# feed_up: second gate pass reloads through a twelve-slot ring made of the finished input buffer and the integer ring

A Trainium2 kernel in raw Bass, reviewed for correctness before it was run.

## The reference

~~~python
import numpy as np
import jax
import jax.numpy as jnp
def _softmax(x, axis=-1):
    return jax.nn.softmax(x, axis=axis)
def _gelu(x):
    return jax.nn.gelu(x, approximate=True)
def _silu(x):
    return jax.nn.silu(x)
def _sigmoid(x):
    return jax.nn.sigmoid(x)
def _layernorm(x, axis=-1, eps=1e-05):
    m = jnp.mean(x, axis=axis, keepdims=True)
    v = jnp.var(x, axis=axis, keepdims=True)
    return (x - m) / jnp.sqrt(v + eps)
def _scatter_add(tgt, idx, src, axis=0):
    return tgt.at[idx].add(src)
def _segment_sum(src, seg, n):
    return jax.ops.segment_sum(src, seg, n)
kernel_name = 'mk_xattn_ffn_d1_seqx_r2_7045af'
def setup_inputs(seed: int=0):
    np.random.seed(seed)
    _w = jnp.asarray
    def _rec_inputs():
        import jax
        import jax.numpy as jnp
        _rk = jax.random.key(seed)
        x = -0.0003929 + 0.9999 * jax.random.normal(jax.random.fold_in(_rk, 1), (4, 2048, 512), jnp.float32)
        _lenS = 2048 - jax.random.randint(jax.random.fold_in(_rk, 7), (4,), 0, max(1, 2048 // 4) + 1, jnp.int32)
        _lenS2 = 154 - jax.random.randint(jax.random.fold_in(_rk, 8), (4,), 0, max(1, 154 // 4) + 1, jnp.int32)
        _ctx_1024P = jax.random.normal(jax.random.fold_in(_rk, 11), (4, 16, 512), jnp.float32)
        _ctx_1024c = jax.random.dirichlet(jax.random.fold_in(_rk, 511), 0.3 * jnp.ones((16,), jnp.float32), (4, 154))
        _ctx_1024t = jnp.einsum('bsk,bkd->bsd', _ctx_1024c, _ctx_1024P)
        _ctx_1024t = _ctx_1024t * jax.lax.rsqrt(jnp.mean(jnp.square(_ctx_1024t)) + 1e-12) * 0.953939
        ctx_1024 = -0.000514642 + 1.00011 * (_ctx_1024t + 0.3 * jax.random.normal(jax.random.fold_in(_rk, 611), (4, 154, 512), jnp.float32))
        itok_BxS_0_511 = jax.random.randint(jax.random.fold_in(_rk, 12), (4, 2048), 0, 256, jnp.int32)
        return (x, ctx_1024, itok_BxS_0_511)
    x, ctx_1024, itok_BxS_0_511 = _rec_inputs()
    def _L0_xattn_setup():
        import jax, jax.numpy as jnp
        import numpy as np
        Q_DIM = 512
        KV_DIM = 512
        D_ATTN = 512
        N_HEADS = 16
        HDIM = D_ATTN // N_HEADS
        LOOKBACK = 3
        KW = LOOKBACK + 1
        SCALE = HDIM ** (-0.5)
        B, LQ, LKV = (4, 2048, 256)
        def _split_heads(x):
            b, l, _ = x.shape
            return x.reshape(b, l, N_HEADS, HDIM).transpose(0, 2, 1, 3)
        key = jax.random.key(seed)
        ks = jax.random.split(key, 6)
        q = jax.random.normal(ks[0], (B, LQ, Q_DIM), dtype=jnp.float32)
        kv_src = jax.random.normal(ks[1], (B, LKV, KV_DIM), dtype=jnp.float32)
        seg_id = jnp.sort(jax.random.randint(ks[2], (B, LQ), 0, LKV), axis=-1)
        Wq = jax.random.normal(ks[3], (D_ATTN, Q_DIM), dtype=jnp.float32) * Q_DIM ** (-0.5)
        Wkv = jax.random.normal(ks[4], (2 * D_ATTN, KV_DIM), dtype=jnp.float32) * KV_DIM ** (-0.5)
        Wo = jax.random.normal(ks[5], (Q_DIM, D_ATTN), dtype=jnp.float32) * D_ATTN ** (-0.5)
        return {'q': q, 'kv_src': kv_src, 'seg_id': seg_id, 'Wq': Wq, 'Wkv': Wkv, 'Wo': Wo}
    _L0_xattn_all = _L0_xattn_setup()
    _L0_xattn_in = {k: v for k, v in _L0_xattn_all.items() if k in ('Wq', 'Wkv', 'Wo')}
    del _L0_xattn_all
    def _L0_ffn_setup():
        import jax, jax.numpy as jnp
        import numpy as np
        BLOCK = 32
        W_BITS = 4
        ACT_BITS = 16
        def act_qdq(x):
            qmax = 2.0 ** (ACT_BITS - 1) - 1.0
            scale = jnp.maximum(jnp.max(jnp.abs(x)) / qmax, 1e-12)
            return jnp.clip(jnp.round(x / scale), -qmax - 1.0, qmax) * scale
        def fixed_qdq_u16(x):
            scale = 1.0 / 65536.0
            return jnp.clip(jnp.round(x / scale), 0.0, 65535.0) * scale
        def lpbq_dequant(w):
            O, I = w.shape
            qmax = 2.0 ** (W_BITS - 1) - 1.0
            wb = w.reshape(O, I // BLOCK, BLOCK)
            s = jnp.maximum(jnp.max(jnp.abs(wb), axis=-1, keepdims=True) / qmax, 1e-12)
            wq = jnp.clip(jnp.round(wb / s), -qmax - 1.0, qmax) * s
            return wq.reshape(O, I)
        key = jax.random.key(seed)
        k1, k2, k3, k4 = jax.random.split(key, 4)
        B, S, H, I = (2, 2048, 512, 1536)
        x = jax.random.normal(k1, (B, S, H), jnp.float32)
        w_gate = jax.random.normal(k2, (I, H), jnp.float32) * 0.02
        w_up = jax.random.normal(k3, (I, H), jnp.float32) * 0.02
        w_down = jax.random.normal(k4, (H, I), jnp.float32) * 0.02
        return {'x': x, 'w_gate': w_gate, 'w_up': w_up, 'w_down': w_down}
    _L0_ffn_all = _L0_ffn_setup()
    _L0_ffn_in = {k: v for k, v in _L0_ffn_all.items() if k in ('w_gate', 'w_up', 'w_down')}
    del _L0_ffn_all
    return {'x': x, 'ctx_1024': ctx_1024, 'itok_BxS_0_511': itok_BxS_0_511, 'L0_xattn_Wq': _L0_xattn_in['Wq'], 'L0_xattn_Wkv': _L0_xattn_in['Wkv'], 'L0_xattn_Wo': _L0_xattn_in['Wo'], 'L0_ffn_w_gate': _L0_ffn_in['w_gate'], 'L0_ffn_w_up': _L0_ffn_in['w_up'], 'L0_ffn_w_down': _L0_ffn_in['w_down']}
def reference(x, ctx_1024, itok_BxS_0_511, L0_xattn_Wq, L0_xattn_Wkv, L0_xattn_Wo, L0_ffn_w_gate, L0_ffn_w_up, L0_ffn_w_down):
    import jax
    import jax.numpy as jnp
    def _L0_xattn_ref(q, kv_src, seg_id, Wq, Wkv, Wo):
        import jax, jax.numpy as jnp
        import numpy as np
        Q_DIM = 512
        KV_DIM = 512
        D_ATTN = 512
        N_HEADS = 16
        HDIM = D_ATTN // N_HEADS
        LOOKBACK = 3
        KW = LOOKBACK + 1
        SCALE = HDIM ** (-0.5)
        B, LQ, LKV = (4, 2048, 256)
        def _split_heads(x):
            b, l, _ = x.shape
            return x.reshape(b, l, N_HEADS, HDIM).transpose(0, 2, 1, 3)
        b, lq, _ = q.shape
        lkv = kv_src.shape[1]
        qh = _split_heads(q @ Wq.T)
        kv = kv_src @ Wkv.T
        k, v = jnp.split(kv, 2, axis=-1)
        kh = _split_heads(k)
        vh = _split_heads(v)
        offsets = jnp.arange(KW)
        gather = seg_id[:, :, None] - offsets
        neg_mask = gather < 0
        gc = jnp.clip(gather, 0, lkv - 1)
        b_idx = jnp.arange(b)[:, None, None]
        k_sel = kh[b_idx, :, gc].transpose(0, 3, 1, 2, 4)
        v_sel = vh[b_idx, :, gc].transpose(0, 3, 1, 2, 4)
        scores = jnp.einsum('bhqd,bhqkd->bhqk', qh, k_sel) * SCALE
        neg_inf = jnp.finfo(scores.dtype).min
        scores = jnp.where(neg_mask[:, None, :, :], neg_inf, scores)
        probs = jax.nn.softmax(scores, axis=-1)
        out = jnp.einsum('bhqk,bhqkd->bhqd', probs, v_sel)
        out = out.transpose(0, 2, 1, 3).reshape(b, lq, D_ATTN)
        return out @ Wo.T
    def _L0_ffn_ref(x, w_gate, w_up, w_down):
        import jax, jax.numpy as jnp
        import numpy as np
        BLOCK = 32
        W_BITS = 4
        ACT_BITS = 16
        def act_qdq(x):
            qmax = 2.0 ** (ACT_BITS - 1) - 1.0
            scale = jnp.maximum(jnp.max(jnp.abs(x)) / qmax, 1e-12)
            return jnp.clip(jnp.round(x / scale), -qmax - 1.0, qmax) * scale
        def fixed_qdq_u16(x):
            scale = 1.0 / 65536.0
            return jnp.clip(jnp.round(x / scale), 0.0, 65535.0) * scale
        def lpbq_dequant(w):
            O, I = w.shape
            qmax = 2.0 ** (W_BITS - 1) - 1.0
            wb = w.reshape(O, I // BLOCK, BLOCK)
            s = jnp.maximum(jnp.max(jnp.abs(wb), axis=-1, keepdims=True) / qmax, 1e-12)
            wq = jnp.clip(jnp.round(wb / s), -qmax - 1.0, qmax) * s
            return wq.reshape(O, I)
        x = act_qdq(x)
        up = act_qdq(x @ lpbq_dequant(w_up).T)
        gate = act_qdq(x @ lpbq_dequant(w_gate).T)
        sig = fixed_qdq_u16(jax.nn.sigmoid(gate))
        gate = act_qdq(gate * sig)
        o = act_qdq(gate * up)
        return o @ lpbq_dequant(w_down).T
    x = x + _L0_xattn_ref(_layernorm(x, axis=-1), ctx_1024, itok_BxS_0_511, L0_xattn_Wq, L0_xattn_Wkv, L0_xattn_Wo)
    x = x + _L0_ffn_ref(_layernorm(x, axis=-1), L0_ffn_w_gate, L0_ffn_w_up, L0_ffn_w_down)
    return x
_drawn_inputs = setup_inputs
def setup_inputs(seed=0):
    import zlib
    import numpy as np
    out = dict(_drawn_inputs(seed))
    spreads = {}
    factors = {}
    for name, (base, spread) in spreads.items():
        noise = np.random.default_rng([zlib.crc32(name.encode()), seed]).standard_normal(out[name].shape)
        drawn = base * np.exp(spread * noise) if base else spread * noise
        out[name] = jnp.asarray(drawn.astype(out[name].dtype))
    for name, factor in factors.items():
        out[name] = (out[name] * factor).astype(out[name].dtype)
    return out
~~~

## The kernel before

This version passed the check below.

Parts that the change does not touch are left out, as marked.

~~~python
import itertools
from contextlib import ExitStack
import concourse.bass as bass
from concourse import mybir
F32 = mybir.dt.float32
F16 = mybir.dt.float16
I16 = mybir.dt.int16
U16 = mybir.dt.uint16
I32 = mybir.dt.int32
ALU = mybir.AluOpType
ACT = mybir.ActivationFunctionType
AX = mybir.AxisListType
PEAK = bass.bass_isa.ReduceOp.max
P = 128
D = 512
DC = D // P
H, HD = 16, 32
W = 4
F = 1536
FC = F // P
QB = 32
BLK = 512
SUB = BLK // P
EPS = 1e-5
QMAX = 32767.0
WMAX = 7.0
TINY = 1e-12
SPAN = 1024.0
KVSCALE = 2.0 ** -14
LOW = -3.0e38
UN = 4
UNITS = FC // UN
UE = UN * BLK
READY = 30
KEPT = 9
def need(eng, sem, value):
    if isinstance(value, int) and value <= 0:
        return
    eng.wait_ge(sem, value)
class Scope:
    def __init__(self, nc, tag):
# ... lines 42 to 50 left out
    def sb(self, name, shape, dt):
        return self.ctx.enter_context(self.nc.sbuf_tensor(f"{self.tag}_{name}", shape, dt))
    def ps(self, name, shape, dt=F32):
        return self.ctx.enter_context(self.nc.psum_tensor(f"{self.tag}_{name}", shape, dt))
    def sem(self, name):
        self.own.append(self.nc.alloc_semaphore(f"{self.tag}_{name}"))
        return self.own[-1]
    def sems(self, names):
        return {n: self.sem(n) for n in names.split()}
def chain(eng, sem):
    count = [0]
    def link(ins):
        count[0] += 1
        ins.then_inc(sem, 1)
        eng.wait_ge(sem, count[0])
    return link
def prepare(nc, keep, x, ctx_t, wkv_t, idx_t, wq_t, wo_t, gate_n, table, B, LKV):
    T = x.shape[0]
    NT = T // P
    PER = NT // B
    ROWS = LKV + 6
    R = B * LKV
    RT = (R + P - 1) // P
    NG = 2 * RT
    XG, XB = 4, 3
    HALF = FC * D // 2
    NBL = FC * D // QB
    HB = NBL // 2
# ... lines 79 to 85 left out
    with Scope(nc, "pr") as s:
# ... lines 87 to 111 left out
        def blocks(t, h):
            return t[:, h * HALF:(h + 1) * HALF].rearrange("p (n k) -> p n k", k=QB)
        def wide(t, h):
            return t[:, h * HB:(h + 1) * HB].unsqueeze(2).to_broadcast([P, HB, QB])
        def flat(t):
            return t.rearrange("p a b -> p (a b)")
        with nc.Block() as block:
# ... lines 119 to 136 left out
            def _(dve):
# ... lines 138 to 180 left out
                for h in range(2):
                    q = q16[:, :].rearrange("p (n k) -> p n k", k=QB)
                    link(nc.vector.tensor_tensor(q, blocks(nat, h), wide(rs, h), ALU.mult))
                    nc.vector.tensor_tensor(blocks(nat, h), q, wide(su, h), ALU.mult).then_inc(m["scaled"], 1)
                    dve.wait_ge(m["scaled"], h + 1)
                    statistics(6)
# ... lines 187 to 203 left out
                statistics(NT)
                dve.wait_ge(m["stat"], len(dve_tiles))
                for t in dve_tiles:
                    last = nc.vector.bn_aggr(mv[:, t, :], stats[:, t, :])
                link(last)
                dve.wait_ge(m["moment"], len(act_tiles))
                by8 = mv[:, :, 1].rearrange("p (a b) -> p a b", b=8)
                nc.vector.tensor_scalar(by8[:, :, 3:4], by8[:, :, 3:4], 1.0 / D, None, ALU.mult)
# ... lines 212 to 296 left out
            def _(pe):
# ... lines 298 to 320 left out
                for g in range(24):
                    part, r = g // 12, g % 12
                    pe.wait_ge(m["n_lo" if part else "n_hi"], r // 6 + 1)
                    need(pe, m["out"], g - 3)
                    src = (nlo if part else nhi)[:, :]
# ... lines 326 to 329 left out
def attention(nc, keep, x, table, x1_d, hT_d, B):
    T = x.shape[0]
    NT = T // P
    NP = NT // 2
    KR, XR = 6, 8
    with Scope(nc, "at") as s:
# ... lines 336 to 364 left out
        def tile(t):
            return 0 <= t < NT
        def ring(p):
            return slice(2 * (p % XR), 2 * (p % XR) + 2)
        with nc.Block() as block:
            @block.sync
            def _(sp):
                for s_ in slots:
                    p = s_ + 3
                    if pair(p):
                        if p >= XR:
                            sp.wait_ge(x1_out[p % XR], 16 * (p // XR))
                            sp.wait_ge(m["hn"], 2 * (p - XR) + 2)
                        sp.dma_start(xs[:, ring(p), :], x_v[p]).then_inc(x_in[p % XR], 16)
                    p = s_ - 4
                    if pair(p):
                        sp.wait_ge(m["x1"], 2 * p + 2)
                        sp.dma_start(x1_v[p], xs[:, ring(p), :]).then_inc(x1_out[p % XR], 16)
                    p = s_ - 5
                    if pair(p):
# ... lines 385 to 579 left out
            def _(pe):
                def project(out, hi, lo, w, slot):
                    todo = [(a, b, c) for c in range(DC) for a, b in ((hi, 0), (hi, 1), (lo, 0))]
                    for q, (a, b, c) in enumerate(todo):
                        mm = nc.tensor.matmul(out[:, :], a[:, slot, c, :], w[b][:, c, :],
                                              start=(q == 0), stop=(q == len(todo) - 1))
                    return mm
                def turn(out, a):
# ... lines 588 to 660 left out
def feed_gate(nc, keep, hT_d, hq_d, raw_d, NB, scale_d, mats):
    wt, g, al_ = keep["gate"], keep["g"], keep["alpha"]
    PAIRS = FC // 2
    NU = NB * UNITS
    HALF = FC * D // 2
    NBL = FC * D // QB
    HB = NBL // 2
    PIECES = 4
    PW = FC * D // PIECES
    LANE, STEP = 3, 18
    with Scope(nc, "ga") as s:
        hT_v = hT_d.rearrange("(b n) p d -> b p n d", n=SUB)
        hb = s.sb("hb", [P, 2, SUB, D], F32)
        hq = s.sb("hq", [P, 2, DC * BLK], I16)
        ah, al = (s.sb(n, [P, 2, SUB, DC, P], F16) for n in ("ah", "al"))
        raw = s.sb("raw", [P, UNITS, UE], F32)
        nat = s.sb("nat", [P, 2, HALF], F32)
        wp, rp, sp_ = (s.sb(n, [P, 2, PW], F32) for n in ("wp", "rp", "sp"))
        q16 = s.sb("q16", [P, PW], I16)
        peak, sc, rs, su = (s.sb(n, [P, NBL], F32) for n in ("peak", "sc", "rs", "su"))
        red, allm, unit = (s.sb(n, [P, 1], F32) for n in ("red_w", "all_w", "unit_w"))
        pp = [s.ps(f"pp{i}", [P, 2, BLK]) for i in range(4)]
        h_in, stored = [s.sem(f"h_in{i}") for i in range(2)], [s.sem(f"stored{i}") for i in range(UNITS)]
        hq_out = [s.sem(f"hq_out{i}") for i in range(2)]
        nat_in, piece_in = [s.sem(f"nat_in{i}") for i in range(2)], [s.sem(f"piece_in{i}") for i in range(2)]
        m = s.sems("h_red h_all dve scales hq ah al mm out peak w_peak w_red w_all w_scales w_sent w_q w_real w_hi w_lo")
        hpeak, peak_v, peak_p = whole_peak(nc, s, m, "h", keep["h_peak"][:, :])
        def kept(i, part, j):
            t = keep[mats[i][2]][part]
            return t[:, :, :].rearrange("p a b -> p (a b)")[:, j * PW:(j + 1) * PW]
        def lane(n):
            i, k = (n - LANE) // STEP, (n - LANE) % STEP
            return (i, k) if 0 <= i < 2 else (None, None)
        with nc.Block() as block:
            @block.sync
# ... lines 696 to 754 left out
            def _(dve):
# ... lines 756 to 793 left out
                def weight_low(i, j):
                    dve.wait_ge(m["w_hi"], 4 * i + j + 1)
                    nc.vector.tensor_tensor(kept(i, 1, j), wp[:, (4 * i + j) % 2, :], kept(i, 0, j), ALU.subtract).then_inc(m["w_lo"], 1)
                split(0)
                for n in range(NU):
# ... lines 799 to 818 left out
            def _(act):
# ... lines 820 to 822 left out
                    need(act, m["al"], b - 1)
                    need(act, hq_out[b % 2], 16 * (b // 2))
                    nc.scalar.activation(hq[:, b % 2, :], hb[:, b % 2].rearrange("p n d -> p (n d)"), ACT.Copy,
                                         scale=g[:, 1:2]).then_inc(m["hq"], 1)
                quantise(0)
                for n in range(NU):
                    b, q = n // UNITS, n % UNITS
                    i, k = lane(n)
                    if i is not None and k in (7, 9, 11, 13):
                        j = k // 2 - 3
                        act.wait_ge(m["w_real"], 4 * i + j + 1)
                        nc.scalar.activation(kept(i, 0, j), wp[:, (4 * i + j) % 2, :], ACT.Copy).then_inc(m["w_hi"], 1)
                    if q == 0 and b + 1 < NB:
                        quantise(b + 1)
                    for h in range(2):
                        act.wait_ge(m["mm"], 2 * n + h + 1)
                        if h == 0:
                            need(act, stored[q], 16 * b)
                        nc.scalar.activation(raw[:, q, h * 2 * BLK:(h + 1) * 2 * BLK],
                                             pp[(2 * n + h) % 4][:, :, :].rearrange("p a t -> p (a t)"), ACT.Copy).then_inc(m["out"], 1)
            @block.tensor
            def _(pe):
                for b in range(NB):
                    pe.wait_ge(m["al"], b + 1)
                    for pair in range(PAIRS):
                        k = b * PAIRS + pair
                        need(pe, m["out"], k - 3)
                        for h in range(2):
                            f = (2 * pair + h) * P
                            todo = [(w, a, c) for c in range(DC) for w, a in ((0, ah), (0, al), (1, ah))]
                            for q, (w, a, c) in enumerate(todo):
                                mm = nc.tensor.matmul(pp[k % 4][:, h, :], wt[w][:, c, f:f + P], a[:, b % 2, :, c, :],
                                                      start=(q == 0), stop=(q == len(todo) - 1))
                        mm.then_inc(m["mm"], 1)
def feed_up(nc, keep, raw, hq_d, up_d, NB, gate_d, gate_q):
    wt, g = keep["up"], keep["g"]
    PAIRS = FC // 2
    NU = NB * UNITS
    GR, QR = 4, 4
    AWAY = NU - KEPT
    SECOND = NU - READY // 2
    spare = [t[:, :, :].rearrange("p a b -> p (a b)").bitcast(I16).rearrange("p (r d) -> p r d", d=UE) for t in keep["gate"]]
    def first_units(n):
        return [u for u in range(NU) if 2 * (u // 3) + (u % 3 == 2) == n]
    def second_units(n):
        return [v for v in range(READY) if SECOND + v // 2 == n]
    def stored_first(r):
        return len(range(r, AWAY, QR))
    with Scope(nc, "up") as s:
        hq = s.sb("hq", [P, DC * BLK], I16)
        ah, al = (s.sb(n, [P, 2, SUB, DC, P], F16) for n in ("ah", "al"))
        gin, ring, more = s.sb("gin", [P, GR, UE], F32), s.sb("gq", [P, QR, UE], I16), s.sb("more", [P, KEPT - 6, UE], I16)
        sig, sq = s.sb("sig", [P, 2, UE], F32), s.sb("sq", [P, UE], U16)
        ab = s.sb("ab", [P, 2, UE], I16)
        pp = [s.ps(f"pp{i}", [P, 2, BLK]) for i in range(4)]
        h_in, stored = s.sem("h_in"), [s.sem(f"stored{i}") for i in range(UNITS)]
        gate_in = [s.sem(f"gate_in{i}") for i in range(GR)]
        gq_in, gq_out = [s.sem(f"gq_in{i}") for i in range(QR)], [s.sem(f"gq_out{i}") for i in range(QR)]
        kept_out = s.sem("kept_out")
        m = s.sems("g_red g_all p_red p_all u_red u_all dve scales ah al mm out peak gq_act gq_dve ab sig sq gpeak g2")
        gpk, gpk_v, gpk_p = whole_peak(nc, s, m, "g", keep["gate_peak"][:, :])
        ppk, ppk_v, ppk_p = whole_peak(nc, s, m, "p", keep["gated_peak"][:, :])
        upk, upk_v, upk_p = whole_peak(nc, s, m, "u", keep["up_peak"][:, :])
        def kept(j):
            return spare[j // 3][:, j % 3, :] if j < 6 else more[:, j - 6, :]
        def integers(u):
            return ring[:, u % QR, :] if u < AWAY else kept(u - AWAY)
        def again(v):
            return kept(v) if v < KEPT else ring[:, (v - KEPT) % QR, :]
        def have_gq(eng, u):
            if u % 3 == 0:
                eng.wait_ge(m["gq_act"], u // 3 + 1)
            else:
                eng.wait_ge(m["gq_dve"], u - u // 3)
        def gq_free(eng, u):
            if QR <= u < AWAY:
                eng.wait_ge(gq_out[u % QR], 16 * (u // QR))
                eng.wait_ge(m["sig"], u - QR + 1)
        def sig_free(eng, k):
            if k < NU + 2:
                need(eng, m["gpeak"], k - 1)
            else:
                eng.wait_ge(m["sq"], k - 1)
        def sq_free(eng, k):
            if k <= NU:
                need(eng, m["gpeak"], k)
            else:
                eng.wait_ge(m["g2"], k - NU)
        with nc.Block() as block:
            @block.sync
            def _(sp):
                def load_h(b):
                    if b < NB:
                        need(sp, m["al"], b)
                        sp.dma_start(hq[:, :], hq_d[b]).then_inc(h_in, 16)
                def load_gate(u):
                    if u < NU:
                        if u >= GR:
                            have_gq(sp, u - GR)
                            sp.wait_ge(m["ab"], u - GR + 1)
                        sp.dma_start(gin[:, u % GR, :], gate_d[u // UNITS, u % UNITS]).then_inc(gate_in[u % GR], 16)
                def store_gate(u):
                    if u < AWAY:
                        have_gq(sp, u)
                        sp.dma_start(gate_q[u], integers(u)).then_inc(gq_out[u % QR], 16)
                def load_again(w):
                    if w < READY - KEPT:
                        if w < QR:
                            sp.wait_ge(m["sig"], AWAY)
                        sp.wait_ge(gq_out[w % QR], 16 * (stored_first(w % QR) + w // QR))
                        sp.dma_start(ring[:, w % QR, :], gate_q[w]).then_inc(gq_in[w % QR], 16)
                def store_gated(v):
                    sp.wait_ge(m["g2"], v + 1)
                    if v < KEPT:
                        sp.dma_start(gate_q[AWAY + v], again(v)).then_inc(kept_out, 16)
                    else:
                        sp.dma_start(gate_q[v - KEPT], again(v)).then_inc(gq_out[(v - KEPT) % QR], 16)
                def store_raw(n):
                    sp.wait_ge(m["peak"], n + 1)
                    sp.dma_start(up_d[n // UNITS, n % UNITS], raw[:, n % UNITS, :]).then_inc(stored[n % UNITS], 16)
                load_h(0)
                for u in range(GR):
                    load_gate(u)
                for n in range(NU):
                    if n % UNITS == 0:
                        load_h(n // UNITS + 1)
                    for u in first_units(n):
                        load_gate(u + GR)
                        store_gate(u)
                    if n == SECOND:
                        for w in range(QR - 1):
                            load_again(w)
                    if n >= 1:
                        store_raw(n - 1)
                    for v in second_units(n - 1):
                        store_gated(v)
                    for v in [v for v in second_units(n - 1) if v >= KEPT]:
                        load_again(v - KEPT + QR - 1)
                store_raw(NU - 1)
                for v in second_units(NU - 1):
                    store_gated(v)
                for q in range(UNITS):
                    sp.wait_ge(stored[q], 16 * NB)
                sp.wait_ge(kept_out, 16 * KEPT)
                for r in range(QR):
                    sp.wait_ge(gq_out[r], 16 * (stored_first(r) + len(range(r, READY - KEPT, QR))))
            @block.gpsimd
            def _(pool):
                gpk_p(pool)
                ppk_p(pool)
                upk_p(pool)
            @block.vector
            def _(dve):
                link = chain(dve, m["dve"])
                gpk_v(dve)
                link(nc.vector.tensor_tensor(g[:, 3:4], g[:, 0:1], keep["alpha"][:, 5:6], ALU.mult))
                dve.wait_ge(m["g_all"], 1)
                quantiser(nc, link, g[:, 4:5], g[:, 5:6], gpk[:, :], g[:, 2:3])
                nc.vector.tensor_scalar(g[:, 6:7], g[:, 4:5], 1.0 / 65536.0, None, ALU.mult).then_inc(m["scales"], 1)
                dve.wait_ge(m["scales"], 1)
                def split(b):
                    dve.wait_ge(h_in, 16 * (b + 1))
                    need(dve, m["mm"], (b - 1) * PAIRS)
                    hi, lo = (t[:, b % 2].rearrange("p n c t -> p (n c t)") for t in (ah, al))
                    nc.vector.tensor_copy(hi, hq[:, :]).then_inc(m["ah"], 1)
                    dve.wait_ge(m["ah"], b + 1)
                    nc.vector.tensor_tensor(lo, hq[:, :], hi, ALU.subtract).then_inc(m["al"], 1)
                def gate_integers(u):
                    if 0 <= u < NU and u % 3:
                        dve.wait_ge(gate_in[u % GR], 16 * (u // GR + 1))
                        gq_free(dve, u)
                        nc.vector.tensor_scalar(integers(u), gin[:, u % GR, :], g[:, 5:6], None, ALU.mult).then_inc(m["gq_dve"], 1)
                def sigmoid_integer(k):
                    dve.wait_ge(m["sig"], k + 1)
                    sq_free(dve, k)
                    nc.vector.tensor_scalar(sq[:, :], sig[:, k % 2, :], 65536.0, 65535.0, ALU.mult, ALU.min).then_inc(m["sq"], 1)
                def first(u):
                    sigmoid_integer(u)
                    gate_integers(u + 2)
                    dve.wait_ge(m["ab"], u + 1)
                    dve.wait_ge(m["sq"], u + 1)
                    nc.vector.tensor_tensor_reduce(out=sig[:, u % 2, :], in0=ab[:, u % 2, :], in1=sq[:, :], scale=1.0,
                                                   scalar=0.0, op0=ALU.mult, op1=ALU.max,
                                                   accum_out=keep["gated_peak"][:, u:u + 1]).then_inc(m["gpeak"], 1)
                def second(v):
                    sigmoid_integer(NU + v)
                    dve.wait_ge(m["sq"], NU + v + 1)
                    nc.vector.scalar_tensor_tensor(out=again(v), in0=sq[:, :], scalar=g[:, 7:8], in1=again(v),
                                                   op0=ALU.mult, op1=ALU.mult).then_inc(m["g2"], 1)
                def up_peak(n):
# ... lines 1013 to 1017 left out
                for n in range(NU):
                    if n % UNITS == 1 and n // UNITS + 1 < NB:
                        split(n // UNITS + 1)
                    for u in first_units(n):
                        first(u)
                    if n == SECOND - 1:
                        dve.wait_ge(m["gpeak"], NU)
                        ppk_v(dve)
                    if n == SECOND:
                        dve.wait_ge(m["p_all"], 1)
                        quantiser(nc, link, g[:, 8:9], g[:, 7:8], ppk[:, :], g[:, 6:7])
                    for v in second_units(n)[:1]:
                        second(v)
                    up_peak(n)
                    for v in second_units(n)[1:]:
                        second(v)
                dve.wait_ge(m["peak"], NU)
                upk_v(dve)
                dve.wait_ge(m["u_all"], 1)
                quantiser(nc, link, g[:, 9:10], g[:, 10:11], upk[:, :], g[:, 3:4])
                link(nc.vector.tensor_tensor(g[:, 11:12], g[:, 8:9], g[:, 9:10], ALU.mult))
            @block.scalar
            def _(act):
                def evict(n, h):
                    act.wait_ge(m["mm"], 2 * n + h + 1)
                    if h == 0:
                        need(act, stored[n % UNITS], 16 * (n // UNITS))
                    nc.scalar.activation(raw[:, n % UNITS, h * 2 * BLK:(h + 1) * 2 * BLK],
                                         pp[(2 * n + h) % 4][:, :, :].rearrange("p a t -> p (a t)"), ACT.Copy).then_inc(m["out"], 1)
                def first(u):
                    act.wait_ge(gate_in[u % GR], 16 * (u // GR + 1))
                    if u % 3 == 0:
                        gq_free(act, u)
                        nc.scalar.activation(integers(u), gin[:, u % GR, :], ACT.Copy, scale=g[:, 5:6]).then_inc(m["gq_act"], 1)
                    need(act, m["gpeak"], u - 1)
                    nc.scalar.activation(ab[:, u % 2, :], gin[:, u % GR, :], ACT.Abs, scale=g[:, 5:6]).then_inc(m["ab"], 1)
                    have_gq(act, u)
                    nc.scalar.activation(sig[:, u % 2, :], integers(u), ACT.Sigmoid, scale=g[:, 4:5]).then_inc(m["sig"], 1)
                def second(v):
                    k = NU + v
                    if v >= KEPT:
                        w = v - KEPT
                        act.wait_ge(gq_in[w % QR], 16 * (w // QR + 1))
                    sig_free(act, k)
                    nc.scalar.activation(sig[:, k % 2, :], again(v), ACT.Sigmoid, scale=g[:, 4:5]).then_inc(m["sig"], 1)
                act.wait_ge(m["scales"], 1)
                for n in range(NU):
                    for u in first_units(n)[:1]:
                        first(u)
                    for v in second_units(n)[:1]:
                        second(v)
                    evict(n, 0)
                    for u in first_units(n)[1:]:
                        first(u)
                    for v in second_units(n)[1:]:
                        second(v)
                    evict(n, 1)
            @block.tensor
            def _(pe):
                for b in range(NB):
                    pe.wait_ge(m["al"], b + 1)
                    for pair in range(PAIRS):
                        k = b * PAIRS + pair
                        need(pe, m["out"], k - 3)
                        for h in range(2):
                            f = (2 * pair + h) * P
                            todo = [(w, a, c) for c in range(DC) for w, a in ((0, ah), (0, al), (1, ah))]
                            for q, (w, a, c) in enumerate(todo):
                                mm = nc.tensor.matmul(pp[k % 4][:, h, :], wt[w][:, c, f:f + P], a[:, b % 2, :, c, :],
                                                      start=(q == 0), stop=(q == len(todo) - 1))
                        mm.then_inc(m["mm"], 1)
def product_peak(nc, keep, raw, gate_q, up_d, NB):
    g = keep["g"]
    N = NB * UNITS
    GR, UR, AR, AHEAD = 6, 5, 6, 4
    ready = [n for n in range(N - UNITS, N)] + list(range(N - KEPT, N - UNITS)) + list(range(READY - KEPT))
    waiting = list(range(READY - KEPT, N - KEPT))
    order, made = [], []
    for i in range(N):
        x = len(waiting) * (i + 1) // N - len(waiting) * i // N
        late = len([k for k in made if k == "late"])
        if x:
            order.append(waiting[late])
            made.append("late")
        else:
            order.append(ready[i - late])
            made.append("act" if (i - late) % 9 in (0, 2, 4, 6, 8) else "dve")
    def nth(i):
        return made[:i].count(made[i])
    loaded = [i for i in range(N) if order[i] < N - UNITS]
    with Scope(nc, "pp") as s:
        ui = s.sb("ui", [P, UR, UE], F32)
        sig, sq = s.sb("sig", [P, 2, UE], F32), s.sb("sq", [P, 2, UE], U16)
        gp, neg = s.sb("gp", [P, 2, UE], F32), s.sb("neg", [P, UE], I16)
        ua = s.sb("ua", [P, 3, UE], I16)
        gq, ga = ([t[:, :, :].rearrange("p a b -> p (a b)").bitcast(I16).rearrange("p (r d) -> p r d", d=UE) for t in keep[n]]
                  for n in ("up", "gate"))
        junk = s.sb("junk", [P, UE], F32)
        gin, uin = [s.sem(f"gin{i}") for i in range(GR)], [s.sem(f"uin{i}") for i in range(UR)]
        m = s.sems("sig sq gp neg ga_late ga_act ga_dve ua prod")
        def slot(t, k):
            return t[k % 6 // 3][:, k % 3, :]
        def have_ga(eng, i):
            eng.wait_ge(m["ga_" + made[i]], nth(i) + 1)
        def gq_done(eng, i):
            eng.wait_ge(m["gp" if made[i] == "late" else "ga_" + made[i]], nth(i) + 1)
        with nc.Block() as block:
            @block.sync
            def _(sp):
                for i in range(-5, N):
                    k = i + 5
                    if k < N:
                        if k >= GR:
                            gq_done(sp, k - GR)
                        sp.dma_start(slot(gq, k), gate_q[order[k]]).then_inc(gin[k % GR], 16)
                    k = i + 4
                    if k in loaded:
# ... lines 1135 to 1139 left out
            def _(act):
                for i in range(-AHEAD, N):
                    k = i + AHEAD
                    if k < N and made[k] == "late":
                        x = nth(k)
                        act.wait_ge(gin[k % GR], 16 * (k // GR + 1))
                        need(act, m["sq"], x - 1)
                        nc.scalar.activation(sig[:, x % 2, :], slot(gq, k), ACT.Sigmoid, scale=g[:, 4:5]).then_inc(m["sig"], 1)
                    k = i + 1
                    if 0 <= k < N and made[k] == "act":
                        act.wait_ge(gin[k % GR], 16 * (k // GR + 1))
                        need(act, m["prod"], k - AR + 1)
                        nc.scalar.activation(slot(ga, k), slot(gq, k), ACT.Abs).then_inc(m["ga_act"], 1)
                    if i >= 0:
                        need(act, m["prod"], i - 2)
                        if i in loaded:
                            j = loaded.index(i)
                            act.wait_ge(uin[j % UR], 16 * (j // UR + 1))
                            from_up = ui[:, j % UR, :]
                        else:
                            from_up = raw[:, order[i] % UNITS, :]
                        nc.scalar.activation(ua[:, i % 3, :], from_up, ACT.Abs, scale=g[:, 10:11]).then_inc(m["ua"], 1)
                        if made[i] == "late":
                            x = nth(i)
                            act.wait_ge(m["gp"], x + 1)
                            need(act, m["prod"], i - AR + 1)
                            nc.scalar.activation(slot(ga, i), gp[:, x % 2, :], ACT.Abs, scale=g[:, 7:8]).then_inc(m["ga_late"], 1)
            @block.vector
            def _(dve):
                for i in range(-3, N):
                    k = i + 3
                    if k < N and made[k] == "late":
                        x = nth(k)
                        dve.wait_ge(m["sig"], x + 1)
                        need(dve, m["gp"], x - 1)
                        nc.vector.tensor_scalar(sq[:, x % 2, :], sig[:, x % 2, :], 65536.0, 65535.0, ALU.mult, ALU.min).then_inc(m["sq"], 1)
                        dve.wait_ge(m["sq"], x + 1)
                        need(dve, m["ga_late"], x - 1)
                        nc.vector.tensor_tensor(gp[:, x % 2, :], slot(gq, k), sq[:, x % 2, :], ALU.mult).then_inc(m["gp"], 1)
                    k = i + 1
                    if 0 <= k < N and made[k] == "dve":
                        x = nth(k)
                        dve.wait_ge(gin[k % GR], 16 * (k // GR + 1))
                        need(dve, m["ga_dve"], x)
                        nc.vector.tensor_scalar(neg[:, :], slot(gq, k), -1.0, None, ALU.mult).then_inc(m["neg"], 1)
                        dve.wait_ge(m["neg"], x + 1)
                        need(dve, m["prod"], k - AR + 1)
                        nc.vector.tensor_tensor(slot(ga, k), slot(gq, k), neg[:, :], ALU.max).then_inc(m["ga_dve"], 1)
                    if i >= 0:
# ... lines 1189 to 1194 left out
def feed_out(nc, keep, gate_q, up_d, x1_d, out, NB):
    g = keep["g"]
    wt = keep["down"]
    NU = NB * UNITS
    GR, UR = 4, 3
    FIRST = READY - KEPT
    out_v = out.rearrange("(b n p) d -> b p n d", p=P, n=SUB)
    x1_v = x1_d.rearrange("(b n) p d -> b p n d", n=SUB)
    def late(n):
        return FIRST <= n < NU - KEPT
    with Scope(nc, "fo") as s:
        gi, ui = s.sb("gi", [P, GR, UE], I16), s.sb("ui", [P, UR, UE], F32)
        sig, sq = s.sb("sig", [P, 2, UE], F32), s.sb("sq", [P, UE], U16)
        gp = s.sb("gp", [P, 2, UE], F32)
        gq, uq = (s.sb(n, [P, 2, UE], I16) for n in ("gq", "uq"))
        oq = s.sb("oq", [P, UE], I16)
        o = s.sb("o", [P, UE], F32)
        oh, ol = ([t[:, :, :].rearrange("p a b -> p (a b)").rearrange("p (f t) -> p f t", t=BLK) for t in keep[n]]
                  for n in ("gate", "up"))
        xb = s.sb("xb", [P, 2, SUB, D], F32)
        py = [s.ps(f"py{i}", [P, D]) for i in range(8)]
        gin, uin = [s.sem(f"gin{i}") for i in range(GR)], [s.sem(f"uin{i}") for i in range(UR)]
        x_in, stored = [s.sem(f"x_in{i}") for i in range(2)], [s.sem(f"stored{i}") for i in range(2)]
        m = s.sems("o_red o_all dve scales sig sq gp gq uq o oq oh ol mm y")
        po, po_v, po_p = whole_peak(nc, s, m, "o", keep["o_peak"][:, :])
        def free_gi(eng, n):
# ... lines 1221 to 1224 left out
        with nc.Block() as block:
            @block.sync
            def _(sp):
# ... lines 1228 to 1231 left out
                for n in range(-6, NU + UNITS):
                    k = n + 6
                    if k < NU:
                        free_gi(sp, k - GR)
                        sp.dma_start(gi[:, k % GR, :], gate_q[k]).then_inc(gin[k % GR], 16)
                    k = n + 5
                    if 0 <= k < NU:
# ... lines 1239 to 1254 left out
            def _(act):
                for n in range(-5, NU):
                    k = n + 5
                    if late(k):
                        x = k - FIRST
                        act.wait_ge(gin[k % GR], 16 * (k // GR + 1))
                        need(act, m["sq"], x - 1)
                        nc.scalar.activation(sig[:, x % 2, :], gi[:, k % GR, :], ACT.Sigmoid, scale=g[:, 4:5]).then_inc(m["sig"], 1)
                    k = n + 4
                    if late(k):
# ... lines 1265 to 1280 left out
            def _(dve):
# ... lines 1282 to 1297 left out
                for n in range(-5, NU + UNITS):
                    k = n + 5
                    if late(k):
                        x = k - FIRST
                        dve.wait_ge(m["sig"], x + 1)
                        need(dve, m["gp"], x)
                        nc.vector.tensor_scalar(sq[:, :], sig[:, x % 2, :], 65536.0, 65535.0, ALU.mult, ALU.min).then_inc(m["sq"], 1)
                        dve.wait_ge(m["sq"], x + 1)
                        need(dve, m["gq"], x - 1)
# ... lines 1307 to 1314 left out
                    if 0 <= k < NU:
                        dve.wait_ge(m["uq"], k + 1)
                        need(dve, m["oq"], k)
                        if late(k):
                            dve.wait_ge(m["gq"], k - FIRST + 1)
                            factor = gq[:, k % 2, :]
                        else:
                            dve.wait_ge(gin[k % GR], 16 * (k // GR + 1))
                            factor = gi[:, k % GR, :]
                        nc.vector.tensor_tensor(o[:, :], factor, uq[:, k % 2, :], ALU.mult).then_inc(m["o"], 1)
# ... lines 1325 to 1334 left out
            def _(pe):
                for b in range(NB):
                    for q in range(UNITS):
                        pe.wait_ge(m["ol"], b * UNITS + q + 1)
                        for t in range(SUB):
# ... lines 1340 to 1343 left out
                            for i, (a, w, f) in enumerate(todo):
                                mm = nc.tensor.matmul(py[k % 8][:, :], a[b % 2][:, f, t * P:(t + 1) * P], wt[w][:, f, :],
                                                      start=(q == 0 and i == 0), stop=(q == UNITS - 1 and i == len(todo) - 1))
                            if q == UNITS - 1:
                                mm.then_inc(m["mm"], 1)
def build(nc, x, ctx_t, idx_t, wq_t, wkv_t, wo_t, gate_n, up_n, up_t, down_n, down_t, out, B, LKV):
    T = x.shape[0]
    NT, NB = T // P, T // BLK
    table = nc.dram_tensor("kv_table", [B * (LKV + 6), 2 * D], F32).ap()
    x1_d = nc.dram_tensor("x1_scratch", [NT, P, D], F32).ap()
    hT_d = nc.dram_tensor("hT_scratch", [NT, P, D], F32).ap()
    gate_d = nc.dram_tensor("gate_scratch", [NB, UNITS, P, UE], F32).ap()
    up_d = nc.dram_tensor("up_scratch", [NB, UNITS, P, UE], F32).ap()
    gate_q = nc.dram_tensor("gate_integers", [NB * UNITS, P + 1, UE], I16).ap()[:, 0:P, :]
    hq_d = nc.dram_tensor("h_integers", [NB, P + 1, DC * BLK], I16).ap()[:, 0:P, :]
    scale_d = nc.dram_tensor("weight_scales", [2, 2, F * D // QB], F32).ap()
    U3 = NB * UNITS
    with Scope(nc, "kept") as s:
        keep = {
            "alpha": s.sb("alpha", [P, 12], F32),
# ... lines 1364 to 1367 left out
        }
        with Scope(nc, "kept") as s_gate:
            keep["gate"] = [s_gate.sb(f"gate{i}", [P, DC, F], F16) for i in range(2)]
            with Scope(nc, "kept") as s_att:
# ... lines 1372 to 1387 left out
def kernel(x, ctx_1024, itok_BxS_0_511, L0_xattn_Wq, L0_xattn_Wkv, L0_xattn_Wo, L0_ffn_w_gate, L0_ffn_w_up,
# ... lines 1389 to 1393 left out
    B, LQ, _ = x.shape
    LKV = ctx_1024.shape[1]
# ... lines 1396 to 1414 left out
    args = [nc.dram_tensor(f"in_{n}", a.shape, mybir.dt.from_np(a.dtype), kind="ExternalInput").ap()
            for n, a in arrays.items()]
    out = nc.dram_tensor("out", (B * LQ, D), mybir.dt.float32, kind="ExternalOutput").ap()
# ... lines 1418 to 1421 left out
~~~

## The change

Once the first pass over the gate units is over, the fp32 input buffer `gin` is idle. The change views it as eight int16 slots, adds the four slots of `ring`, and uses all twelve as a deeper prefetch ring for the gate integers that the second pass reads back from DRAM. Loads are issued two per trip, several trips ahead of ScalarE. Each slot has its own semaphore for loads and another for stores, so `gq_out` now counts only first-pass stores.

~~~diff
--- before.py
+++ after.py
@@ -858,8 +858,9 @@
     wt, g = keep["up"], keep["g"]
     PAIRS = FC // 2
     NU = NB * UNITS
     GR, QR = 4, 4
+    AR = 2 * GR + QR
     AWAY = NU - KEPT
     SECOND = NU - READY // 2
     spare = [t[:, :, :].rearrange("p a b -> p (a b)").bitcast(I16).rearrange("p (r d) -> p r d", d=UE) for t in keep["gate"]]
     def first_units(n):
@@ -871,14 +872,16 @@
     with Scope(nc, "up") as s:
         hq = s.sb("hq", [P, DC * BLK], I16)
         ah, al = (s.sb(n, [P, 2, SUB, DC, P], F16) for n in ("ah", "al"))
         gin, ring, more = s.sb("gin", [P, GR, UE], F32), s.sb("gq", [P, QR, UE], I16), s.sb("more", [P, KEPT - 6, UE], I16)
+        wide = gin[:, :, :].rearrange("p a b -> p (a b)").bitcast(I16).rearrange("p (r d) -> p r d", d=UE)
         sig, sq = s.sb("sig", [P, 2, UE], F32), s.sb("sq", [P, UE], U16)
         ab = s.sb("ab", [P, 2, UE], I16)
         pp = [s.ps(f"pp{i}", [P, 2, BLK]) for i in range(4)]
         h_in, stored = s.sem("h_in"), [s.sem(f"stored{i}") for i in range(UNITS)]
         gate_in = [s.sem(f"gate_in{i}") for i in range(GR)]
-        gq_in, gq_out = [s.sem(f"gq_in{i}") for i in range(QR)], [s.sem(f"gq_out{i}") for i in range(QR)]
+        gq_out = [s.sem(f"gq_out{i}") for i in range(QR)]
+        again_in, again_out = [s.sem(f"again_in{i}") for i in range(AR)], [s.sem(f"again_out{i}") for i in range(AR)]
         kept_out = s.sem("kept_out")
         m = s.sems("g_red g_all p_red p_all u_red u_all dve scales ah al mm out peak gq_act gq_dve ab sig sq gpeak g2")
         gpk, gpk_v, gpk_p = whole_peak(nc, s, m, "g", keep["gate_peak"][:, :])
         ppk, ppk_v, ppk_p = whole_peak(nc, s, m, "p", keep["gated_peak"][:, :])
@@ -887,9 +890,12 @@
             return spare[j // 3][:, j % 3, :] if j < 6 else more[:, j - 6, :]
         def integers(u):
             return ring[:, u % QR, :] if u < AWAY else kept(u - AWAY)
         def again(v):
-            return kept(v) if v < KEPT else ring[:, (v - KEPT) % QR, :]
+            if v < KEPT:
+                return kept(v)
+            r = (v - KEPT) % AR
+            return wide[:, r, :] if r < 2 * GR else ring[:, r - 2 * GR, :]
         def have_gq(eng, u):
             if u % 3 == 0:
                 eng.wait_ge(m["gq_act"], u // 3 + 1)
             else:
@@ -926,18 +932,22 @@
                         have_gq(sp, u)
                         sp.dma_start(gate_q[u], integers(u)).then_inc(gq_out[u % QR], 16)
                 def load_again(w):
                     if w < READY - KEPT:
-                        if w < QR:
-                            sp.wait_ge(m["sig"], AWAY)
-                        sp.wait_ge(gq_out[w % QR], 16 * (stored_first(w % QR) + w // QR))
-                        sp.dma_start(ring[:, w % QR, :], gate_q[w]).then_inc(gq_in[w % QR], 16)
+                        if w < AR:
+                            sp.wait_ge(m["sig"], NU)
+                            sp.wait_ge(m["ab"], NU)
+                            for r in range(QR):
+                                sp.wait_ge(gq_out[r], 16 * stored_first(r))
+                        else:
+                            sp.wait_ge(again_out[w % AR], 16 * (w // AR))
+                        sp.dma_start(again(KEPT + w), gate_q[w]).then_inc(again_in[w % AR], 16)
                 def store_gated(v):
                     sp.wait_ge(m["g2"], v + 1)
                     if v < KEPT:
                         sp.dma_start(gate_q[AWAY + v], again(v)).then_inc(kept_out, 16)
                     else:
-                        sp.dma_start(gate_q[v - KEPT], again(v)).then_inc(gq_out[(v - KEPT) % QR], 16)
+                        sp.dma_start(gate_q[v - KEPT], again(v)).then_inc(again_out[(v - KEPT) % AR], 16)
                 def store_raw(n):
                     sp.wait_ge(m["peak"], n + 1)
                     sp.dma_start(up_d[n // UNITS, n % UNITS], raw[:, n % UNITS, :]).then_inc(stored[n % UNITS], 16)
                 load_h(0)
@@ -948,25 +958,25 @@
                         load_h(n // UNITS + 1)
                     for u in first_units(n):
                         load_gate(u + GR)
                         store_gate(u)
-                    if n == SECOND:
-                        for w in range(QR - 1):
-                            load_again(w)
                     if n >= 1:
                         store_raw(n - 1)
                     for v in second_units(n - 1):
                         store_gated(v)
-                    for v in [v for v in second_units(n - 1) if v >= KEPT]:
-                        load_again(v - KEPT + QR - 1)
+                    if n >= SECOND:
+                        load_again(2 * (n - SECOND))
+                        load_again(2 * (n - SECOND) + 1)
                 store_raw(NU - 1)
                 for v in second_units(NU - 1):
                     store_gated(v)
                 for q in range(UNITS):
                     sp.wait_ge(stored[q], 16 * NB)
                 sp.wait_ge(kept_out, 16 * KEPT)
                 for r in range(QR):
-                    sp.wait_ge(gq_out[r], 16 * (stored_first(r) + len(range(r, READY - KEPT, QR))))
+                    sp.wait_ge(gq_out[r], 16 * stored_first(r))
+                for r in range(AR):
+                    sp.wait_ge(again_out[r], 16 * len(range(r, READY - KEPT, AR)))
             @block.gpsimd
             def _(pool):
                 gpk_p(pool)
                 ppk_p(pool)
@@ -1056,9 +1066,9 @@
                 def second(v):
                     k = NU + v
                     if v >= KEPT:
                         w = v - KEPT
-                        act.wait_ge(gq_in[w % QR], 16 * (w // QR + 1))
+                        act.wait_ge(again_in[w % AR], 16 * (w // AR + 1))
                     sig_free(act, k)
                     nc.scalar.activation(sig[:, k % 2, :], again(v), ACT.Sigmoid, scale=g[:, 4:5]).then_inc(m["sig"], 1)
                 act.wait_ge(m["scales"], 1)
                 for n in range(NU):
~~~

## The check

The check is the build for the chip, then a run in the instruction-level simulator with its race detector on. The run must end, and the outputs must be finite and agree with the reference within bounds. The ways it can end:

A. it passes
B. a data race: two accesses to the same memory (SBUF, PSUM or DRAM) that nothing orders, a PSUM bank conflict among them
C. a semaphore race: a wait that different increments can meet, or an increment or clear that is not ordered with a wait and can change what the wait sees
D. deadlock or hang: instructions wait on each other for ever, whether the build finds the cycle, the simulator stops, or the run times out
E. NaN or inf turns up in an output or on the way
F. wrong values: finite, but they differ from the reference by more than the check allows
G. a read of memory that was never written or still holds another tile's data, or an access out of bounds
H. the build refuses the kernel: no space, an operand or instruction that the hardware rules do not allow, or a check of the builder such as low-precision accumulation
I. the chip stops the program with an error

## The review, before the run

Constants: NB = 16, UNITS = 3, NU = 48, AWAY = 39, SECOND = 33, READY - KEPT = 21, AR = 12. First-pass units end at n = 31. Second-pass units run two per trip over n = 33..47.

**`gin` reused as `wide` (highest risk).** Its readers are ScalarE (`gq_act` for u%3 == 0, and `ab`) and VectorE (`gq_dve`). The first twelve loads wait for `m["sig"]` and `m["ab"]` at NU.
- `ab` at 48 covers every Abs read.
- Before its last first-pass sigmoid, ScalarE calls `have_gq(act, 47)`, which waits for `gq_dve` at 47 - 15 = 32. That is all of VectorE's conversions.
- `have_gq(act, 45)` waits for `gq_act` at 16, which is all of ScalarE's conversions.
- Every `gate_in` load was waited for by ScalarE, and `load_gate` stops at u = 47.

So `sig` at 48 orders all earlier use of `gin` before the new loads.

**`ring` reused for r = 8..11.** Its writers and its sigmoid readers are covered by the same chain. Its store DMAs are covered by the `gq_out` waits at 16 * `stored_first(r)`, with counts 10, 10, 10, 9 and sum 39. The same waits order each DRAM read of `gate_q[w]` after its first-pass store. Loads with w >= 12 follow them in SP's program order.

**Slot turnover.** For w = 12..20 the load waits for `again_out[w % AR]` at 16, the store of v = w - 3.
- That store is issued at trip 34 + (w-3)//2 and the load at trip 33 + w//2.
- For w = 12 these are trips 38 and 39. For w = 13 both are trip 39, but `store_gated` comes before `load_again` in the trip. Odd w up to 19 is the same, and even w has a trip to spare.

SP therefore never waits for a store that it has yet to issue. The store waits for `g2`, so both the sigmoid read and the in-place VectorE write have finished.

**Load semaphores.** ScalarE waits for `again_in[w % AR]` at 16 * (w//12 + 1). The second load of a slot is issued only after the chain ScalarE, VectorE `g2`, store, `again_out`. Two loads are never pending on one semaphore. The final `again_out` waits count 2 for r = 0..8 and 1 for r = 9..11, which makes 21.

**Deadlock.** SP at trip n first needs `peak` n, so it needs only ScalarE and VectorE trips up to n - 1. The load for v = w + 9 is issued at trip 33 + w//2, and ScalarE needs it at trip 33 + (w+9)//2, at least four trips later. Raw eviction needs `store_raw(n-3)`, which SP issues at the top of trip n - 2. The SP waits ahead of it are on work of earlier trips or on issued DMAs. There is no cycle.

**DRAM.** `gate_q[w]` is rewritten only after its own reload was seen through `again_in` and `g2`. Units 39..47 still use `kept_out`. Later phases see the same processed set, 0..20 and 39..47.

**Indices and shapes.** The view `gin[:, :, :]...bitcast(I16)` has 16384 int16 elements per partition, so eight rows of 2048, matching 2 * GR. `again` indexes 0..7 there and 0..3 in `ring`. Shapes match `gate_q[w]`.

**Resources.** No SBUF is added. Semaphores rise by 20, to about 57 in this scope, against the 256 on the core, of which some are reserved. `Scope` keeps them in `self.own`, which suggests that they are released with the scope.

**Numerics.** The arithmetic and the integers are unchanged; only their location differs.

**Least trusted place.** `wide` is a bitcast from a 4-byte to a 2-byte dtype, while the other visible bitcasts are F16 to I16. If the builder did not rescale the last dimension, the view would have four rows and `wide[:, 4, :]` would fail at build. A size-changing bitcast on a contiguous row is an ordinary operation, so this is a small risk.

Chances: A 0.92, B 0.02, C 0.01, D 0.01, E 0.003, F 0.007, G 0.005, H 0.02, I 0.005.

Forecast: A

## The result

The version passed the check. It also gave the right result on a Trainium2 chip.

## Why

No run with a part left out and no earlier try of this design is shown, so the code's ordering carries the explanation. Every slip below is not run.

**`gin` reused as eight int16 slots.** First-pass units still pass through `gin` up to u = 47. The first twelve loads wait with `sp.wait_ge(m["sig"], NU)` and `sp.wait_ge(m["ab"], NU)`. ScalarE's last sigmoid comes after `have_gq(act, 47)`, which waits for `gq_dve` at 32, the total of VectorE's conversions. All sixteen of ScalarE's own conversions were waited for by u = 45. So every reader of `gin` has finished.

These waits also have a backup. `store_raw(n - 1)` now stands before the loads in a trip. At n = 33 it waits for `peak` at 33. VectorE's `up_peak(32)` follows `first(47)`, which waited for `sig` and `ab` at 48. If `peak` is raised in `up_peak`, whose body is left out, keeping the old `AWAY` bound would probably have been hidden at this position. It would become dangerous if the loads moved earlier.

**`ring` reused as slots 8 to 11.** The last stores from `ring` are those of u = 35 to 38. `gq_free` waits only for stores up to u = 34, because it acts only for u below `AWAY`. In the new code before the first reload, only the loop `sp.wait_ge(gq_out[r], 16 * stored_first(r))` waits for the last four, with counts 10, 10, 10 and 9. Without it, no wait on the `gq_out` counts of these last four stores would precede loads w = 8 to 11.

**Turnover of the twelve slots.** The load of w = 12 or more waits for `again_out[w % AR]` at 16, which is the store of v = w - 3. For w = 13 both the store and the load fall in SP trip 39. `store_gated(v)` stands before `load_again` in the trip, so the store is already issued when SP waits. With the two swapped, the waiting load would come before the store in the same SP stream, and SP would wait for its own later instruction: a deadlock at w = 13.

Waiting for `g2` in place of `again_out` would leave the load without a wait for the store DMA that reads the slot.

**Counts.** Each slot has at most one load in flight, so `again_in` at 16 or 32 can be met only by the load meant. The final waits ask for two stores on slots 0 to 8 and one on 9 to 11, which makes 21 = READY - KEPT. `gq_out` now ends at 39 first-pass stores.

**Data.** `again(v)` gives the same slot to the load, the sigmoid, the in-place product and the store. VectorE does not wait for `again_in` itself. It waits for `sig`, which for a reloaded unit ScalarE raises only after waiting for `again_in`. The store back to `gate_q[v - KEPT]` waits for `g2`, so it cannot overtake the reload of the same row.

**The view.** `wide` turns 4 x 2048 fp32 words into 8 x 2048 int16. The build and the right results show that it scaled as counted.

The evidence does not settle whether the deeper ring is faster, nor which of the overlapping waits are needed. Part of `Scope` and the bodies of `whole_peak` and `up_peak` are left out.

## On a chip

The version did give the right result on a Trainium2 chip, but one right result does not prove every ordering at other DMA timings. The Trainium skill's page on DMA says that two transfers in flight on one semaphore can satisfy a wait early; the reload ring avoids this with one load semaphore per slot and a load that waits for the slot's previous store. The speed of the deeper prefetch rests on nothing shown.

## The review in hindsight

The forecast was right. The step that decided it was the turnover count: "For w = 13 both are trip 39, but `store_gated` comes before `load_again` in the trip." That closes the tightest case, odd w from 13 to 19, where the load and the store it waits for fall in the same SP trip.

The place named least trusted, the size-changing bitcast, held: the build accepted it and the values agreed.

One step was too short. "SP at trip n first needs `peak` n" skips `load_h`, which at n = 33, 36, 39 and 42 first waits for `al`. At n = 33 that is `al` at 12, met by `split(11)` in VectorE trip 31, so the conclusion stands.

The review also did not note that the `sig` and `ab` waits are probably covered already by `store_raw`, now ahead of the loads. It rested the ordering of `gin` on them.

## What to carry to other kernels

When an idle buffer is reused as a prefetch ring, list every earlier reader and writer, DMA stores included, and find the wait that covers the last use by each; waits inside the old loop often stop one ring length short. When one queue issues both the store that frees a slot and the load that refills it, count the trip of each, and where they fall in the same trip check that the store stands first. Check too that each slot's loads and stores are counted apart from those of other slots wherever several are in flight and a wait asks for less than their total, and, where the store and the reload are on different queues or may move a shared byte on different SDMA engines, that the reload waits for the slot's store to complete; otherwise a wait can be met by another transfer, or a load can overwrite data that a store is still reading.
